# Denser, table-driven schedule for the row-by-row fetches on the SP and ACT queues, a later start of the close gather throttle, and a reordered vector step

A Trainium2 kernel in raw Bass, reviewed for correctness before it was run.

## The reference

~~~python
import numpy as np
import jax
import jax.numpy as jnp
def _softmax(x, axis=-1):
    return jax.nn.softmax(x, axis=axis)
def _gelu(x):
    return jax.nn.gelu(x, approximate=True)
def _silu(x):
    return jax.nn.silu(x)
def _sigmoid(x):
    return jax.nn.sigmoid(x)
def _layernorm(x, axis=-1, eps=1e-05):
    m = jnp.mean(x, axis=axis, keepdims=True)
    v = jnp.var(x, axis=axis, keepdims=True)
    return (x - m) / jnp.sqrt(v + eps)
def _scatter_add(tgt, idx, src, axis=0):
    return tgt.at[idx].add(src)
def _segment_sum(src, seg, n):
    return jax.ops.segment_sum(src, seg, n)
kernel_name = 'mk_gnn_resnorm_d1_gnn_r8_602edb'
def setup_inputs(seed: int=0):
    np.random.seed(seed)
    _w = jnp.asarray
    def _rec_inputs():
        import jax
        import jax.numpy as jnp
        _gk = jax.random.key(seed)
        x = -0.0003713 + 1 * jax.random.normal(jax.random.fold_in(_gk, 1), (6250, 128), jnp.float32)
        _s = jax.random.randint(jax.random.fold_in(_gk, 2), (50000,), 0, 6250, jnp.int32)
        _d = jax.random.randint(jax.random.fold_in(_gk, 3), (50000,), 0, 6250, jnp.int32)
        _loop = jnp.arange(6250, dtype=jnp.int32)
        src = jnp.concatenate([_s, _d, _loop])
        dst = jnp.concatenate([_d, _s, _loop])
        _o = jnp.argsort(dst, stable=True)
        src = src[_o]
        dst = dst[_o]
        edge_attr_64 = 0.000102155 + 1.00015 * jax.random.normal(jax.random.fold_in(_gk, 11), (106250, 64), jnp.float32)
        edge_weight = jax.random.uniform(jax.random.fold_in(_gk, 13), (106250,), jnp.float32, 0.0, 0.999999)
        return (x, src, dst, edge_attr_64, edge_weight)
    x, src, dst, edge_attr_64, edge_weight = _rec_inputs()
    def _L0_gnn_setup():
        import jax, jax.numpy as jnp
        import numpy as np
        N_NODES = 12500
        N_EDGES = 62500
        IN_CH = 128
        EDGE_CH = 64
        def _glorot(key, shape):
            fan_in, fan_out = (shape[0], shape[1])
            lim = (6.0 / (fan_in + fan_out)) ** 0.5
            return jax.random.uniform(key, shape, jnp.float32, -lim, lim)
        key = jax.random.key(seed)
        ks = jax.random.split(key, 14)
        x = jax.random.normal(ks[0], (N_NODES, IN_CH), jnp.float32)
        edge_index = jax.random.randint(ks[1], (2, N_EDGES), 0, N_NODES, jnp.int64)
        edge_attr = jax.random.normal(ks[2], (N_EDGES, EDGE_CH), jnp.float32)
        timestamps = jax.random.uniform(ks[3], (N_EDGES,), jnp.float32)
        We1 = _glorot(ks[4], (EDGE_CH, 2 * EDGE_CH))
        be1 = jnp.zeros((2 * EDGE_CH,), jnp.float32)
        We2 = _glorot(ks[5], (2 * EDGE_CH, IN_CH))
        be2 = jnp.zeros((IN_CH,), jnp.float32)
        Wt = _glorot(ks[6], (1, IN_CH))
        bt = jnp.zeros((IN_CH,), jnp.float32)
        Wn1 = _glorot(ks[7], (2 * IN_CH, IN_CH))
        bn1 = jnp.zeros((IN_CH,), jnp.float32)
        Wn2 = _glorot(ks[8], (IN_CH, IN_CH))
        bn2 = jnp.zeros((IN_CH,), jnp.float32)
        return {'x': x, 'edge_index': edge_index, 'edge_attr': edge_attr, 'timestamps': timestamps, 'We1': We1, 'be1': be1, 'We2': We2, 'be2': be2, 'Wt': Wt, 'bt': bt, 'Wn1': Wn1, 'bn1': bn1, 'Wn2': Wn2, 'bn2': bn2}
    _L0_gnn_all = _L0_gnn_setup()
    _L0_gnn_in = {k: v for k, v in _L0_gnn_all.items() if k in ('We1', 'be1', 'We2', 'be2', 'Wt', 'bt', 'Wn1', 'bn1', 'Wn2', 'bn2')}
    del _L0_gnn_all
    return {'x': x, 'src': src, 'dst': dst, 'edge_attr_64': edge_attr_64, 'edge_weight': edge_weight, 'L0_gnn_We1': _L0_gnn_in['We1'], 'L0_gnn_be1': _L0_gnn_in['be1'], 'L0_gnn_We2': _L0_gnn_in['We2'], 'L0_gnn_be2': _L0_gnn_in['be2'], 'L0_gnn_Wt': _L0_gnn_in['Wt'], 'L0_gnn_bt': _L0_gnn_in['bt'], 'L0_gnn_Wn1': _L0_gnn_in['Wn1'], 'L0_gnn_bn1': _L0_gnn_in['bn1'], 'L0_gnn_Wn2': _L0_gnn_in['Wn2'], 'L0_gnn_bn2': _L0_gnn_in['bn2']}
def reference(x, src, dst, edge_attr_64, edge_weight, L0_gnn_We1, L0_gnn_be1, L0_gnn_We2, L0_gnn_be2, L0_gnn_Wt, L0_gnn_bt, L0_gnn_Wn1, L0_gnn_bn1, L0_gnn_Wn2, L0_gnn_bn2):
    import jax
    import jax.numpy as jnp
    def _L0_gnn_ref(x, edge_index, edge_attr, timestamps, We1, be1, We2, be2, Wt, bt, Wn1, bn1, Wn2, bn2):
        import jax, jax.numpy as jnp
        import numpy as np
        N_NODES = 12500
        N_EDGES = 62500
        IN_CH = 128
        EDGE_CH = 64
        def _glorot(key, shape):
            fan_in, fan_out = (shape[0], shape[1])
            lim = (6.0 / (fan_in + fan_out)) ** 0.5
            return jax.random.uniform(key, shape, jnp.float32, -lim, lim)
        ts = timestamps[:, None]
        ef = jax.nn.relu(edge_attr @ We1 + be1) @ We2 + be2
        tw = jax.nn.sigmoid(ts @ Wt + bt)
        ef = ef * tw
        row, col = (edge_index[0], edge_index[1])
        combined = jnp.concatenate([x[row], ef], axis=1)
        msg = jax.nn.relu(combined @ Wn1 + bn1) @ Wn2 + bn2
        out = jax.ops.segment_sum(msg, col, num_segments=x.shape[0])
        return out + x
    edge_index = jnp.stack([src, dst])
    x = _layernorm(x + _L0_gnn_ref(x, edge_index, edge_attr_64, edge_weight, L0_gnn_We1, L0_gnn_be1, L0_gnn_We2, L0_gnn_be2, L0_gnn_Wt, L0_gnn_bt, L0_gnn_Wn1, L0_gnn_bn1, L0_gnn_Wn2, L0_gnn_bn2), axis=-1)
    return x
_drawn_inputs = setup_inputs
def setup_inputs(seed=0):
    import zlib
    import numpy as np
    out = dict(_drawn_inputs(seed))
    spreads = {'L0_gnn_be1': (0.0, 0.1),
     'L0_gnn_be2': (0.0, 0.1),
     'L0_gnn_bt': (0.0, 0.678),
     'L0_gnn_bn1': (0.0, 0.1),
     'L0_gnn_bn2': (0.0, 0.1)}
    factors = {'edge_weight': 8.0, 'L0_gnn_Wt': 7.903}
    for name, (base, spread) in spreads.items():
        noise = np.random.default_rng([zlib.crc32(name.encode()), seed]).standard_normal(out[name].shape)
        drawn = base * np.exp(spread * noise) if base else spread * noise
        out[name] = jnp.asarray(drawn.astype(out[name].dtype))
    for name, factor in factors.items():
        out[name] = (out[name] * factor).astype(out[name].dtype)
    return out
~~~

## The kernel before

This version passed the check below.

Parts that the change does not touch are left out, as marked.

~~~python
from contextlib import ExitStack
import concourse.bass as bass
from concourse import mybir
ALU = mybir.AluOpType
ACT = mybir.ActivationFunctionType
AX_X = mybir.AxisListType.X
F32 = mybir.dt.float32
BF16 = mybir.dt.bfloat16
I32 = mybir.dt.int32
DVE_ENGINE = mybir.EngineType.DVE
PE_ENGINE = mybir.EngineType.PE
ACT_ENGINE = mybir.EngineType.Activation
SP_ENGINE = mybir.EngineType.SP
P = 128
TILES = 4
GE = TILES * P
SG = 4
SE = SG * GE
W = 64
EPS = 1e-5
NEWTON = 3
NEWTON_START = 0x5f375a86
RSTD_STEPS = 3 + 3 * NEWTON
ROOT_BY = 8.0 / 3.0
BT = 4
XCH = 2
RING = 4
PAIR = 2
PE2 = PAIR * GE
EF_LAG, MSG_LAG, H_LAG, SUM_LAG, ADD_LAG, SUPER_LAG = 1, 2, 3, 3, 4, 6
RAW, RAW_BEFORE = 8, 4
ORDER = [0, 2, 1, 3]
SRC_AT = 7
W1, IDS = W + 1, 13
PART = (6, PAIR * TILES - 6)
CLOSE_FROM = 20
SPARE = range(8, 10)
FETCH_ROWS, FETCH_STEPS = 16, 8
FETCHED = list(range(14, 103, FETCH_STEPS))
ACT_ROWS, ACT_STEPS, ACT_FROM = 12, 11, 6
ACT_FETCHED = [p + (p in FETCHED) for p in range(ACT_FROM + ACT_STEPS, 102, ACT_STEPS)]
def gnn_kernel(nc, x, src, dst, edge_attr, edge_weight, We1, be1, We2, be2, Wt, bt, Wn1, bn1, Wn2, bn2, out):
    N, C = x.shape
    E, F = edge_attr.shape
    SUPERS = 1 + E // SE
    G = SUPERS * SG
    SHARED = SUPERS * SE - E
    PAIRS = G // PAIR
    BODY = 4
    SLOTS = PAIR * BODY
    TURNS = SUPERS // 2
    FIRST_TURN = -(-(SPARE.stop + MSG_LAG) // BODY)
    SPAN_TABLES = 4
    SUFFIX_STEPS = next(n for n in range(16) if 1 << n >= SUPERS)
    STEPS = PAIRS + SUPER_LAG - 1
    ROWS = [P, G - P]
    BN = BT * P
    FULL = N // BN
    LAST = N - FULL * BN
    BLOCKS = [(P, BT)] * FULL + [(LAST, 1)]
    CHUNKS = FULL // XCH
    JOBS = BLOCKS + [(P, BT)] * RAW_BEFORE
    ZERO = -(-(N + W) // len(BLOCKS))
    assert C == P and F == 64 and E % SE and SUPERS % 2 == 0 and P < G <= 2 * P
    assert FULL % XCH == 0 and 0 < LAST <= P and 0 < SHARED <= GE
    assert TILES * C == BT * C and BT * C == BN and RAW == 2 * SG == SLOTS and RAW_BEFORE == SG
    table = nc.dram_tensor("node_table", (N, C), F32).ap()
    spans_dram = nc.dram_tensor("spans_dram", (G, 2), I32).ap()
    with ExitStack() as ctx:
        def sb(name, shape, dt=F32):
            return ctx.enter_context(nc.sbuf_tensor(name, shape, dt))
        def psum(name, shape):
            return ctx.enter_context(nc.psum_tensor(name, shape, F32))
        def sem(name):
            return ctx.enter_context(nc.semaphore(name))
        ident = sb("ident", [P, P])
        window_ids = sb("window_ids", [P, W])
        split_ids = sb("split_ids", [P, W1 // IDS, IDS + 1])
        we1 = sb("we1", [P, C])
        we2 = sb("we2", [P, C])
# ... lines 81 to 84 left out
        bn2_all = sb("bn2_all", [P, C])
        x_sb = sb("x_sb", [P, len(BLOCKS), BT * C])
        staged_own = sb("staged_own", [P, 3, BT * C])
        raw_own = sb("raw_own", [P, RAW - RAW_BEFORE, GE])
# ... lines 89 to 211 left out
        def wait(eng, semaphore, value):
            if not (isinstance(value, int) and value <= 0):
                eng.wait_ge(semaphore, value)
        def wait_table(eng):
            for r, n in enumerate((RING, RING, len(BLOCKS) - 2 * RING)):
                eng.wait_ge(table_out[r], 16 * n)
        def live(i, k, lag):
            return not isinstance(i, int) or 0 <= i * BODY + k - lag < PAIRS
        def upto(n):
            return min(n, PAIRS) if isinstance(n, int) else n
        def super_at(i, k):
            return i * 2 + (k - SUPER_LAG) // 2
        def super_live(i, k):
            return k % 2 == 0 and (not isinstance(i, int) or 0 <= super_at(i, k) < SUPERS)
        def super_place(k):
            return (k - SUPER_LAG) * PAIR % SLOTS
# ... lines 228 to 268 left out
        STAGE, TILE, Y, SCALE, ROWS_AT = 0, 1, 3, 0, 1
# ... lines 270 to 286 left out
        def least_of(engine, g):
            return nc.values_load_multi_w_load_instructions(
                spans[0:1, bass.ds(g, PAIR), 0], engines=(engine,), min_val=0, max_val=N - 1,
                skip_runtime_bounds_check_because="the least of the group's nodes, which the inputs bound")[1]
        def numbers_of(engine, p, parts):
            g = p * PAIR + PAIR - 1
            return nc.values_load_multi_w_load_instructions(
                src_rows[g % P:g % P + 1, g // P, :].rearrange("a (j p) -> a j p", j=TILES)
                [:, ORDER[TILES - 1], parts.start:parts.stop], engines=(engine,), min_val=0, max_val=N - 1,
                skip_runtime_bounds_check_because="the edge's source node, which the inputs bound")[1]
        def rows_of(p):
            if p in SPARE:
                return raw_own[:, (p - SPARE.start) * PAIR:(p - SPARE.start + 1) * PAIR, :]
            at = (p if p < SPARE.start else p - len(SPARE)) % BODY * PAIR
            return gathered[:, at:at + PAIR, :]
        def landing(p, part):
            if p in SPARE:
                return spare_in[p - SPARE.start][part], 16 * PART[part]
            n = p if p < SPARE.start else p - len(SPARE)
            return gather_in[n % BODY][part], n // BODY * (16 * PART[part])
        def added_for(p):
            if p >= CLOSE_FROM:
                return p - 1
            if p in SPARE:
                return RAW_BEFORE // PAIR + p - SPARE.start + 1
            return max(p - (BODY - 1) - (len(SPARE) if p < SPARE.stop + BODY else 0), 0)
        def by_group(a):
            return [a[E - SE:E].rearrange("(g e) -> g e", e=GE),
# ... lines 315 to 324 left out
        N_WEIGHTS = len(loads_act) + len(loads_sp)
        @block.sync
        def _(sp):
# ... lines 328 to 330 left out
            def load_rows(tile, a, landed):
                last, first, second = by_group(a)
                for to, of in ((tile[0:SG, 0, :], last), (tile[SG:P, 0, :], first), (tile[0:ROWS[1], 1, :], second)):
                    sp.dma_start(to, of).then_inc(landed, 16)
            def edges_of(n):
# ... lines 336 to 346 left out
                             edge_weight[bass.ds(edges_of(n), PE2)].rearrange("(a e) -> a e", a=1).to_broadcast([P, PE2]))\
                    .then_inc(ew_in[n % BODY], 16)
            def load_raw_e(n, a, b):
                part = src[E - SE:E] if a < SG else src[0:SE]
                sp.dma_start(raw_e[:, a:b, :], part.rearrange("(g p j) -> p g j", p=P, j=TILES)
                             [:, a % SG:(b - 1) % SG + 1, :]).then_inc(raw_e_in[n], 16)
            load_raw_e(0, 0, 2)
            for c in range(CHUNKS):
                load_x(c)
                if c == 1:
                    load_raw_e(1, 2, 4)
                if c == 3:
                    load_raw_e(2, 4, 8)
                    load_rows(src_rows, src, src_in)
            sp.dma_start(x_sb[0:LAST, FULL, 0:C], x_last).then_inc(x_in[CHUNKS], 16)
            load_rows(dst_rows, dst, dst_in)
            for to, of in loads_sp:
                sp.dma_start(to, of).then_inc(weights_in, 16)
            for b, (rows, n) in enumerate(BLOCKS):
                sp.wait_ge(table_ready, b + 1)
                sp.dma_start(table_blocks[:, b, :] if b < FULL else table_last,
                             table_sb[b][0:rows, 0:n * C]).then_inc(table_out[min(b // RING, 2)], 16)
                if b == RING:
                    load_edges(0)
                    load_edges(1)
            load_weights_of(0)
            load_weights_of(1)
            sp.wait_ge(span_ready, 2)
            for r in range(2):
                sp.dma_start(spans_dram[r * P:r * P + ROWS[r], :], span_i[0:ROWS[r], r, :]).then_inc(span_out, 16)
            load_edges(2)
            load_edges(3)
            sp.wait_ge(span_out, 32)
            sp.dma_start(spans[:, :, :], spans_dram.rearrange("(a g) k -> a g k", a=1)).then_inc(spans_in, 16)
            for to, of in loads_late:
                sp.dma_start(to, of).then_inc(late_in, 16)
            load_weights_of(2)
            load_weights_of(3)
            def fetch_rows(n):
                f, at = divmod(n - (FETCHED[0] - FETCH_STEPS + 4), FETCH_STEPS)
                if not 0 <= f < len(FETCHED) or at * FETCH_ROWS >= P:
                    return
                if f == 0 and at == 0:
                    wait_table(sp)
                if at == 0 and f > 1:
                    sp.wait_ge(placed, f - 1)
                parts = range(at * FETCH_ROWS, min((at + 1) * FETCH_ROWS, P))
                rows = numbers_of(SP_ENGINE, FETCHED[f], parts)
                for part, row in zip(parts, rows):
                    sp.dma_start(fetched[part:part + 1, f % 2, :], table[bass.ds(row, 1), :])\
                        .then_inc(rows_in[f % 2], 16)
            for n in range(BODY, PAIRS):
                sp.wait_ge(eaT_ps, n - BODY + 1)
                load_edges(n)
                if n == BODY:
                    sp.wait_ge(src_in, 48)
                fetch_rows(n)
                sp.wait_ge(tw_ready, n - BODY + 1)
                load_weights_of(n)
            for n in range(PAIRS, FETCHED[-1] + 4):
                fetch_rows(n)
            sp.wait_ge(last.y_done, 1)
            sp.dma_start(out_last, x_sb[0:LAST, FULL, 0:C]).then_inc(y_out, 16)
        @block.gpsimd
        def _(pool):
            pool.memset(ident[:, :], 0.0).then_inc(ident_ready, 1)
            pool.wait_ge(ident_ready, 1)
            pool.affine_select(out=ident[:, :], in_=ident[:, :], compare_op=ALU.not_equal, fill=1.0,
                               base=0, pattern=[[-1, P]], channel_multiplier=1).then_inc(ident_ready, 1)
            pool.iota(window_ids[:, :], pattern=[[1, W]], base=0, channel_multiplier=0,
                      allow_small_or_imprecise_dtypes=True).then_inc(window_ids_ready, 1)
            pool.iota(split_ids[:, :, :], pattern=[[IDS, W1 // IDS], [1, IDS + 1]], base=0, channel_multiplier=0,
                      allow_small_or_imprecise_dtypes=True).then_inc(window_ids_ready, 1)
            pool.memset(eps_c[:, :], ROOT_BY * ROOT_BY * EPS).then_inc(zero_ready, 1)
            pool.memset(zero_c[:, :], 0.0).then_inc(zero_ready, 1)
            def gather_rows(to, rows, index, landed, by=16):
                pool.indirect_dma_start(to, None, rows, bass.IndirectOffsetOnAxis(index, 0)).then_inc(landed, by)
            for g in range(RAW):
                if g % 2 == 0 and g <= SG:
                    pool.wait_ge(raw_e_in[g // 2], 16)
                for t in range(TILES):
                    gather_rows(raw_rows[g][:, t * C:(t + 1) * C], x, raw_e[:, g, ORDER[t]:ORDER[t] + 1], raw_in[g])
            pool.wait_ge(src_e_ready, 2)
            wait_table(pool)
            for p in range(RAW // PAIR, PAIRS):
                if p >= RAW // PAIR + BODY:
                    pool.wait_ge(pre_ready, added_for(p))
                    pool.nop(nofuse=True)
                for q in range(PAIR):
                    for t in range(TILES):
                        if p in FETCHED + ACT_FETCHED and q * TILES + t == PAIR * TILES - 1:
                            continue
                        if p < PAIRS - 1:
# ... lines 440 to 442 left out
                        gather_rows(rows_of(p)[:, q, t * C:(t + 1) * C], table,
                                    src_e[:, p * PAIR + q, t:t + 1], landed,
                                    32 if p in FETCHED + ACT_FETCHED and q * TILES + t == PAIR * TILES - 2 else 16)
        @block.scalar
        def _(act):
            for to, of in loads_first:
                act.dma_start(to, of).then_inc(wn1_in, 16)
            for to, of in loads_act:
                act.dma_start(to, of).then_inc(weights_in, 16)
            act.wait_ge(zero_ready, 2)
            nc.scalar.activation(shift[:, 0:1], zero_c[:, :], ACT.Sigmoid).then_inc(full.y_done, 1)
            def zero_counts(b):
                at = slice(b * ZERO, min(N + W, (b + 1) * ZERO))
                nc.scalar.activation(counts[:, at], zero_c[:, :].to_broadcast([P, at.stop - at.start]), ACT.Copy)\
                    .then_inc(tables_zero, 1)
            for b, (rows, n) in enumerate(JOBS):
                act.wait_ge(xT_ps, b + 1)
                wait(act, table_ps, b - (RING - 1))
                nc.scalar.activation(xT[:, b % RING, 0:n, 0:rows],
                                     xT_banks[b % 2].rearrange("p (t n) -> p t n", t=BT)[:, 0:n, 0:rows],
                                     ACT.Copy).then_inc(xT_ready, 1)
                if b < len(BLOCKS):
                    zero_counts(b)
            act.wait_ge(weights_in, 16 * N_WEIGHTS)
            blocks = count_blocks(act, "act_blocks")
            act_staged = count_blocks(act, "act_staged")
            def copy_sums(g, k):
                act.wait_ge(sum_ps, g + 1)
                nc.scalar.activation(found[:, k % BODY, :, 0, :], pair_sums, ACT.Copy).then_inc(sums_ready, 1)
            def place_rows(p):
                act.wait_ge(pre_ready, p - (BODY - 1))
                to = rows_of(p)[:, PAIR - 1, (TILES - 1) * C:TILES * C]
                if p in FETCHED:
                    f = FETCHED.index(p)
                    act.wait_ge(rows_in[f % 2], (f // 2 + 1) * (16 * P))
                    nc.scalar.activation(to, fetched[:, f % 2, :], ACT.Copy).then_inc(placed, 1)
                else:
                    f = ACT_FETCHED.index(p)
                    act.wait_ge(act_rows_in[f % 2], (f // 2 + 1) * (16 * P))
                    nc.scalar.activation(to, act_fetched[:, f % 2, :], ACT.Copy).then_inc(act_placed, 1)
            def fetch_rows(s):
                f, at = divmod(s - ACT_FROM, ACT_STEPS)
                if not 0 <= f < len(ACT_FETCHED) or at * ACT_ROWS >= P:
                    return
                if f == 0 and at == 0:
                    act.wait_ge(src_in, 48)
                    wait_table(act)
                if at == 0 and f > 1:
                    act.wait_ge(act_placed, f - 1)
                parts = range(at * ACT_ROWS, min((at + 1) * ACT_ROWS, P))
                rows = numbers_of(ACT_ENGINE, ACT_FETCHED[f], parts)
                for part, row in zip(parts, rows):
                    act.dma_start(act_fetched[part:part + 1, f % 2, :], table[bass.ds(row, 1), :])\
                        .then_inc(act_rows_in[f % 2], 16)
            def relu(at):
                return nc.scalar.activation(at, at, ACT.Relu)
            def last_step(at):
                copy_sums(PAIRS - 2, PAIRS - 2)
                act.wait_ge(last_pre, 1)
                relu(h[:, at, :]).then_inc(last_h, 1)
                for t in range(TILES):
                    act.wait_ge(last_pre, 2 + t)
                    relu(h[:, at + 1, t * C:(t + 1) * C]).then_inc(last_h, 1)
            def copy_raw(n):
                act.wait_ge(raw_xT_ps, n + 1)
                nc.scalar.activation(raw_xT, raw_bank, ACT.Copy).then_inc(raw_xT_ready, 1)
            def step(i, k):
                s = i * BODY + k
                if s >= PAIRS + 2:
                    if s == PAIRS + 2:
                        last_step((PAIRS - 1) % BODY * PAIR)
                    return
                if live(i, k, ADD_LAG):
                    copy_sums(s - ADD_LAG, k - ADD_LAG)
                if TILE < k <= TILE + BT // 2 and 1 <= i < TURNS:
                    finish_one(act, blocks, low["now"], lambda b: copy_tiles((k - TILE - 1) * 2), False)
                if live(i, k, H_LAG):
                    g = s - H_LAG
                    at = g % BODY * PAIR
                    act.wait_ge(pre_ready, g + 1)
                    relu(h[:, at:at + PAIR, :].rearrange("p q e -> p (q e)")).then_inc(h_ready, 1)
                if s - 1 in FETCHED + ACT_FETCHED:
                    place_rows(s - 1)
                if live(i, k, 0):
                    act.wait_ge(eaT_ps, s + 1)
                    if s > BODY:
                        act.wait_ge(h1_ps, s - 1)
                    nc.scalar.activation(eaT[:, k % 2, :], psT[:, :], ACT.Copy).then_inc(eaT_ready, 1)
                if s < RAW - RAW_BEFORE - 1:
# ... lines 532 to 535 left out
                if s == 1:
                    act.wait_ge(table_out[1], 16 * RING)
                if live(i, k, 0):
                    if s < BODY:
                        for n in ([], [0], [1], [2, 3])[s]:
# ... lines 541 to 548 left out
            def weigh(s):
# ... lines 550 to 553 left out
                if s < RAW // PAIR:
                    to = to.rearrange("c (o q i p) -> c q o i p", o=2, q=PAIR, i=2)
                    of = of.rearrange("c q (p i o) -> c q o i p", i=2, o=2)
                    parts = [(to[:, q, :, :, :], of[:, q, :, :, :]) for q in range(PAIR)]
                else:
                    parts = [(to.rearrange("c (o m p) -> c o m p", o=2, p=P),
                              of.rearrange("c q (i o p) -> c o (q i) p", i=2, o=2))]
                for to, of in parts:
                    made = nc.scalar.activation(to, of, ACT.Sigmoid, bias=bt_c[:, :], scale=wt_c[:, :])
                made.then_inc(tw_ready, 1)
# ... lines 564 to 567 left out
            def copy_tiles(t):
                nc.scalar.activation(y_rows[:, t:t + 2, :].rearrange("p t c -> p (t c)"), y_ps, ACT.Copy)\
                    .then_inc(y_copied, 1)
            def make_rows(room, b, tiles):
                act.wait_ge(room.shift_ready, b + 1)
                act.nop(nofuse=True)
                for t in tiles:
                    nc.scalar.activation(room.x_at(b, t, 1).rearrange("p a c -> p (a c)"), room.y[:, t, :],
                                         ACT.Identity, bias=shift[:, t:t + 1], scale=rstd[:, t:t + 1])\
# ... lines 577 to 620 left out
        def _(pe):
            def transpose_ids(a, b):
                rows = ids_f[0:ROWS[b], a, b, :].rearrange("g (j p) -> g j p", j=TILES)
                for q, j in enumerate(ORDER):
                    mm = nc.tensor.transpose(ids_banks[a][b][:, q * P:q * P + ROWS[b]], rows[:, j, :],
                                             ident[0:ROWS[b], 0:ROWS[b]])
                if a == 1 and b == 0:
                    rows = ids_f[0:RAW, a, b, :].rearrange("g (p j) -> g j p", j=TILES)
                    for q, j in enumerate(ORDER):
                        mm = nc.tensor.transpose(ids_banks[a][b][:, q * P:q * P + RAW], rows[:, j, :],
                                                 ident[0:RAW, 0:RAW])
                mm.then_inc((src_ps, dst_ps)[a], 1)
            def transpose_x(b):
                rows, n = JOBS[b]
                if b >= len(BLOCKS):
                    pe.wait_ge(raw_in[b - len(BLOCKS)], 16 * TILES)
                elif b % XCH == 0:
                    pe.wait_ge(x_in[b // XCH], 16)
                wait(pe, xT_ready, b - 1)
                of = x_sb[0:rows, b, :] if b < len(BLOCKS) else raw_rows[b - len(BLOCKS)]
                for q in range(n):
                    mm = nc.tensor.transpose(xT_banks[b % 2][:, q * P:q * P + rows],
# ... lines 643 to 658 left out
            for b in range(2, 4):
                transpose_x(b)
            for b in range(2, len(JOBS)):
                if b + 2 < len(JOBS):
                    transpose_x(b + 2)
                multiply_x(b)
# ... lines 665 to 707 left out
            def step(i, k):
# ... lines 709 to 711 left out
                raw = isinstance(i, int) and i == 0
                if k == TILE and not (isinstance(i, int) and not 1 <= i < TURNS):
                    low["now"] = lowest_of(PE_ENGINE, i)
                if raw and k == 3:
                    raw_product(3)
                    pe.wait_ge(late_in, 32)
                if live(i, k, 0):
                    wait(pe, eaT_ready, s)
                    pe.wait_ge(ea_in[k], i * 16 + 16)
# ... lines 721 to 727 left out
                if raw and k == 0:
                    pe.wait_ge(dst_moved, 2)
                    pe.wait_ge(table_ready, len(JOBS) - 1)
                    for r in range(2):
                        transpose_ids(1, r)
                late_sums = isinstance(i, int) and s in (SUM_LAG, PAIRS + 1)
                if not late_sums:
                    sums_step(i, k, s)
                if live(i, k, MSG_LAG):
                    g = s - MSG_LAG
                    if isinstance(i, int) and g == PAIRS - 1:
                        pe.wait_ge(pre_ready, PAIRS - 1)
                    if raw and k == MSG_LAG:
                        pe.wait_ge(dst_e_ready, 2)
                    pe.wait_ge(efw_ready, g + 1)
# ... lines 743 to 766 left out
                if live(i, k, EF_LAG):
                    if raw and k == EF_LAG:
                        pe.wait_ge(table_ready, len(JOBS))
                        pe.wait_ge(h1_ready, 1)
                    if not raw:
# ... lines 772 to 814 left out
            def follow_gathers(s, part):
                p = s - MSG_LAG
                if isinstance(p, int) and RAW // PAIR <= p < PAIRS - 1:
                    landed, count = landing(p, part)
                    pe.wait_ge(landed, count)
            def raw_transposes(n):
                pe.wait_ge(raw_in[RAW_BEFORE + n], 16 * TILES)
# ... lines 822 to 864 left out
        def _(dve):
# ... lines 866 to 871 left out
            def find_spans(b):
                for n, op in enumerate((ALU.min, ALU.max)):
                    nc.vector.tensor_reduce(span_f[0:ROWS[b], b, n:n + 1], ids_f[0:ROWS[b], 1, b, :], AX_X, op)\
                        .then_inc(span_found, 1)
# ... lines 876 to 883 left out
            def add_bias_of(b):
                rows, n = JOBS[b]
                dve.wait_ge(table_ps, b + 1)
                add_bias(table_sb[b][0:rows, 0:n * C] if b < len(BLOCKS) else raw_rows[b - len(BLOCKS)],
                         table_banks[b % 4]).then_inc(table_ready, 1)
            def find_lowest():
# ... lines 890 to 897 left out
                nc.vector.tensor_reduce(least_from[:, 0, 0:SUPERS], spans[:, :, 0].rearrange("a (m g) -> a m g", g=SG),
                                        AX_X, ALU.min).then_inc(lowest_step, 1)
                dve.wait_ge(spans_ready, 2)
                nc.vector.tensor_reduce(widest_all[:, :], widest[:, :], AX_X, ALU.max).then_inc(spans_ready, 1)
                for n in range(SUFFIX_STEPS):
                    dve.wait_ge(lowest_step, n + 2)
                    nc.vector.tensor_tensor(least_from[:, (n + 1) % 2, 0:SUPERS], least_from[:, n % 2, 0:SUPERS],
                                            least_from[:, n % 2, 1 << n:(1 << n) + SUPERS], ALU.min)\
                        .then_inc(lowest_step, 1)
                dve.wait_ge(lowest_step, SUFFIX_STEPS + 2)
# ... lines 908 to 932 left out
            dve.wait_ge(wn1_in, 32)
            for b in range(len(JOBS)):
                add_bias_of(b)
                ids_part(b)
            dve.wait_ge(window_ids_ready, 2)
            dve.wait_ge(weights_in, 16 * N_WEIGHTS)
            dve.wait_ge(tables_zero, 1 + len(BLOCKS))
            windows = dve.alloc_register("dve_windows")
            dve.reg_mov(windows, 0)
# ... lines 942 to 945 left out
            def find_hits(to, dst_at):
                tiles = to.shape[1]
                return nc.vector.tensor_tensor(
                    to, window_ids[:, :].rearrange("p (a w) -> p a w", a=1).to_broadcast([P, tiles, W]),
                    dst_at.rearrange("p (t a) -> p t a", a=1).to_broadcast([P, tiles, W]), ALU.is_equal)
            def add_tiles(to, hot):
                return nc.vector.tensor_reduce(to, hot.rearrange("p t w -> p w t"), AX_X, ALU.add)
# ... lines 953 to 989 left out
            def hot(g, k, q):
                dst = dst_of(g * PAIR + q)
                for t in range(TILES):
                    made = nc.vector.tensor_scalar(
                        onehot[:, (k - MSG_LAG) % 2, q * TILES + t, :].rearrange("p (a b) -> p a b", b=IDS),
                        split_ids[:, :, 0:IDS], dst[:, t:t + 1], None, ALU.is_equal)
                made.then_inc(onehot_ready, 1)
            def hits(g, k):
                dve.wait_ge(onehot_ready, (g + 1) * PAIR)
                nc.vector.tensor_reduce(
                    found[:, (k - MSG_LAG) % BODY, :, 1, :],
                    onehot[:, (k - MSG_LAG) % 2, :, 0:W].rearrange("p (q t) w -> p q w t", q=PAIR), AX_X, ALU.add)\
                    .then_inc(hits_ready, 1)
            def second_layer(g, k):
# ... lines 1004 to 1008 left out
            def first_layer(g, k):
                dve.wait_ge(h1_ps, g + 1)
                nc.vector.tensor_scalar(h1[:, k % 2, :], psH[:, :, :].rearrange("p r e -> p (r e)"), be1_c[:, :], 0.0,
                                        ALU.add, ALU.max).then_inc(h1_ready, 1)
            def pre(g, i, k):
                place = (k - MSG_LAG) % BODY
                at = slice(place * PAIR, (place + 1) * PAIR)
                dve.wait_ge(msg_ps, g + 1)
                if isinstance(g, int) and g < RAW // PAIR:
                    rows = raw_pairs[g]
                    if g < RAW_BEFORE // PAIR:
                        dve.wait_ge(table_ready, len(BLOCKS) + (g + 1) * PAIR)
                    else:
                        dve.wait_ge(raw_ready, (g + 1) * PAIR - RAW_BEFORE)
                else:
                    slot = (place - len(SPARE)) % BODY * PAIR
                    rows = rows_of(g) if isinstance(g, int) else gathered[:, slot:slot + PAIR, :]
                    for part in range(2):
                        landed, count = (landing(g, part) if isinstance(g, int)
                                         else (gather_in[slot // PAIR][part], (i - 1) * (16 * PART[part])))
                        dve.wait_ge(landed, count)
                make_pre(h[:, at, :], psM[:, :, :], rows).then_inc(pre_ready, 1)
            def step(i, k):
# ... lines 1032 to 1035 left out
                    more_windows(super_at(i, k), s, widest_of(DVE_ENGINE, super_at(i, k)))
                    if isinstance(i, int) and super_at(i, k) == SUPERS - 1:
                        stage_first_counts()
                if isinstance(i, int) and s > PAIRS:
                    last_step(s)
                    return
                if live(i, k, ADD_LAG):
                    g = s - ADD_LAG
                    lows = ahead.pop(k) if k in ahead else least_of(DVE_ENGINE, g * PAIR)
                    dve.wait_ge(sums_ready, g + 1)
                    wait(dve, acc_added, g * PAIR)
                    add_found(lows[0], (k - ADD_LAG) % BODY, 0).then_inc(acc_added, 1)
                if live(i, k, MSG_LAG):
                    g = s - MSG_LAG
                    if isinstance(g, int) and g == 0:
                        dve.wait_ge(dst_e_ready, 2)
                    hot(g, k, 0)
                if live(i, k, ADD_LAG):
                    g = s - ADD_LAG
                    dve.wait_ge(acc_added, g * PAIR + 1)
                    add_found(lows[1], (k - ADD_LAG) % BODY, 1).then_inc(acc_added, 1)
                if live(i, k, MSG_LAG):
                    hot(s - MSG_LAG, k, 1)
                    hits(s - MSG_LAG, k)
                if isinstance(i, int) and s == PAIRS:
                    dve.wait_ge(sum_ps, PAIRS - 2)
                    for q in range(PAIR):
                        hot(PAIRS - 1, k + 1, q)
                    hits(PAIRS - 1, k + 1)
                    for n in range(PAIRS - 3, PAIRS):
                        last_lows[n] = least_of(DVE_ENGINE, n * PAIR)
                    second_layer(PAIRS - 1, k)
                    pre(PAIRS - 2, i, k)
                    return
                if isinstance(i, int) and s == 0:
                    for r in range(2):
                        dve.wait_ge(dst_ps, 1 + r)
                        spread(dst_e, 1, r, dst_e_ready)
                    add_raw_bias(0)
                if live(i, k, 0) and not (isinstance(i, int) and s < BODY):
                    first_layer(s, k)
                if live(i, k, MSG_LAG):
                    pre(s - MSG_LAG, i, k)
                if isinstance(i, int) and s == 2:
                    add_raw_bias(2)
                if live(i, k, EF_LAG):
                    if isinstance(i, int) and s < ADD_LAG:
                        dve.wait_ge(tw_ready, s - EF_LAG + 1)
                    second_layer(s - EF_LAG, k)
                if isinstance(i, int) and s == 1:
                    add_raw_bias(1)
                    find_lowest()
                if k < BODY - 1 and live(i, k + 1, ADD_LAG):
                    ahead[k + 1] = least_of(DVE_ENGINE, (s + 1 - ADD_LAG) * PAIR)
            last_lows = {}
            def last_step(s):
                at = (PAIRS - 1) % BODY * PAIR
                if s == PAIRS + 1:
                    g = s - ADD_LAG
                    dve.wait_ge(sums_ready, g + 1)
                    for q in range(PAIR):
                        dve.wait_ge(acc_added, g * PAIR + q)
                        add_found(last_lows[g][q], g % BODY, q).then_inc(acc_added, 1)
                    dve.wait_ge(hits_ready, PAIRS)
                    for n in range(2 * PAIR):
                        if n == 0:
                            dve.wait_ge(acc_added, (g + 1) * PAIR)
                        else:
                            dve.wait_ge(last_counted, n)
                        g, q = PAIRS - 2 + n // PAIR, n % PAIR
                        add_at(counts, last_lows[g][q], found[:, g % BODY, q, 1, :]).then_inc(last_counted, 1)
                    if not checked[DVE_ENGINE]:
                        stage_first_counts()
                    dve.wait_ge(msg_ps, PAIRS)
                    dve.wait_ge(last_gather_in[0], 16 * TILES)
                    make_pre(h[:, at, :], psM[:, 0, :], rows_of(PAIRS - 1)[:, 0, :]).then_inc(last_pre, 1)
                    for t in range(TILES // 2):
                        pre_tile(at + 1, t)
                if s == PAIRS + 2:
                    dve.wait_ge(sums_ready, PAIRS - 1)
                    for q in range(PAIR):
                        add_sums(PAIRS - 2, q, found[:, (PAIRS - 2) % BODY, q, 0, :])
# ... lines 1118 to 1216 left out
            def finish(i, k):
                if k == SCALE and not (isinstance(i, int) and not 2 <= i <= TURNS):
                    finish_one(dve, blocks, lowest_of(DVE_ENGINE, i - 1), block_scale, True)
                if k == STAGE and not (isinstance(i, int) and not 1 <= i < TURNS):
                    low["now"] = lowest_of(DVE_ENGINE, i)
                if k == Y and not (isinstance(i, int) and not 1 <= i < TURNS):
                    finish_one(dve, blocks, low["now"], block_y, False)
            def y_of(b):
# ... lines 1225 to 1282 left out
_INS = ['x', 'src', 'dst', 'edge_attr_64', 'edge_weight', 'L0_gnn_We1', 'L0_gnn_be1', 'L0_gnn_We2', 'L0_gnn_be2',
        'L0_gnn_Wt', 'L0_gnn_bt', 'L0_gnn_Wn1', 'L0_gnn_bn1', 'L0_gnn_Wn2', 'L0_gnn_bn2']
_OUT = ((6250, 128), 'float32')
def kernel(**inputs):
# ... lines 1287 to 1292 left out
    for name in _INS:
        a = _np.ascontiguousarray(inputs[name])
        arrays[f"in_{name}"] = a
        args.append(nc.dram_tensor(f"in_{name}", a.shape, _mybir.dt.from_np(a.dtype), kind="ExternalInput").ap())
    shape, dtype = _OUT
    args.append(nc.dram_tensor("out_y", shape, _mybir.dt.from_np(_np.dtype(dtype)), kind="ExternalOutput").ap())
# ... lines 1299 to 1302 left out
~~~

## The change

The kernel relieves the GpSimd gather queue by having SP and ACT fetch some 128-row tiles with plain one-row DMAs; ACT then copies each such tile into its gather slot. The change replaces the fixed rows-per-step arithmetic with explicit tables built by `row_steps`, so that more tiles move off the gather queue: 13 instead of 12 on SP, 9 instead of 8 on ACT. It also keeps gathers running further ahead until pair 40, and lets the vector engine run `pre` before `first_layer`, so that the message result is consumed sooner.

~~~diff
--- before.py
+++ after.py
@@ -32,14 +32,25 @@
 ORDER = [0, 2, 1, 3]
 SRC_AT = 7
 W1, IDS = W + 1, 13
 PART = (6, PAIR * TILES - 6)
-CLOSE_FROM = 20
+CLOSE_FROM = 40
 SPARE = range(8, 10)
-FETCH_ROWS, FETCH_STEPS = 16, 8
-FETCHED = list(range(14, 103, FETCH_STEPS))
-ACT_ROWS, ACT_STEPS, ACT_FROM = 12, 11, 6
-ACT_FETCHED = [p + (p in FETCHED) for p in range(ACT_FROM + ACT_STEPS, 102, ACT_STEPS)]
+def row_steps(first, tiles):
+    steps, ends = {}, []
+    for f, rows in enumerate(tiles):
+        for n, count in enumerate(rows):
+            at = sum(rows[:n])
+            steps[first + n] = (f, range(at, at + count))
+        first += len(rows)
+        ends.append(first)
+        assert sum(rows) == P
+    return steps, ends
+EVEN, DENSE = 8 * [16], 3 * [20, 16] + [20]
+FETCH_STEPS, FETCHED = row_steps(10, [EVEN] + 4 * [DENSE, DENSE, EVEN])
+FETCHED = [n + 4 - 8 for n in FETCHED]
+ACT_STEPS, ACT_FETCHED = row_steps(6, [16 * [8]] + 8 * [2 * [16, 12, 12, 12, 12]])
+ACT_FETCHED = [p + (p in FETCHED) for p in ACT_FETCHED]
 def gnn_kernel(nc, x, src, dst, edge_attr, edge_weight, We1, be1, We2, be2, Wt, bt, Wn1, bn1, Wn2, bn2, out):
     N, C = x.shape
     E, F = edge_attr.shape
     SUPERS = 1 + E // SE
@@ -382,16 +393,15 @@
                 sp.dma_start(to, of).then_inc(late_in, 16)
             load_weights_of(2)
             load_weights_of(3)
             def fetch_rows(n):
-                f, at = divmod(n - (FETCHED[0] - FETCH_STEPS + 4), FETCH_STEPS)
-                if not 0 <= f < len(FETCHED) or at * FETCH_ROWS >= P:
+                if n not in FETCH_STEPS:
                     return
-                if f == 0 and at == 0:
+                f, parts = FETCH_STEPS[n]
+                if f == 0 and parts.start == 0:
                     wait_table(sp)
-                if at == 0 and f > 1:
+                if parts.start == 0 and f > 1:
                     sp.wait_ge(placed, f - 1)
-                parts = range(at * FETCH_ROWS, min((at + 1) * FETCH_ROWS, P))
                 rows = numbers_of(SP_ENGINE, FETCHED[f], parts)
                 for part, row in zip(parts, rows):
                     sp.dma_start(fetched[part:part + 1, f % 2, :], table[bass.ds(row, 1), :])\
                         .then_inc(rows_in[f % 2], 16)
@@ -480,17 +490,16 @@
                     f = ACT_FETCHED.index(p)
                     act.wait_ge(act_rows_in[f % 2], (f // 2 + 1) * (16 * P))
                     nc.scalar.activation(to, act_fetched[:, f % 2, :], ACT.Copy).then_inc(act_placed, 1)
             def fetch_rows(s):
-                f, at = divmod(s - ACT_FROM, ACT_STEPS)
-                if not 0 <= f < len(ACT_FETCHED) or at * ACT_ROWS >= P:
+                if s not in ACT_STEPS:
                     return
-                if f == 0 and at == 0:
+                f, parts = ACT_STEPS[s]
+                if f == 0 and parts.start == 0:
                     act.wait_ge(src_in, 48)
                     wait_table(act)
-                if at == 0 and f > 1:
+                if parts.start == 0 and f > 1:
                     act.wait_ge(act_placed, f - 1)
-                parts = range(at * ACT_ROWS, min((at + 1) * ACT_ROWS, P))
                 rows = numbers_of(ACT_ENGINE, ACT_FETCHED[f], parts)
                 for part, row in zip(parts, rows):
                     act.dma_start(act_fetched[part:part + 1, f % 2, :], table[bass.ds(row, 1), :])\
                         .then_inc(act_rows_in[f % 2], 16)
@@ -1071,12 +1080,12 @@
                     for r in range(2):
                         dve.wait_ge(dst_ps, 1 + r)
                         spread(dst_e, 1, r, dst_e_ready)
                     add_raw_bias(0)
+                if live(i, k, MSG_LAG):
+                    pre(s - MSG_LAG, i, k)
                 if live(i, k, 0) and not (isinstance(i, int) and s < BODY):
                     first_layer(s, k)
-                if live(i, k, MSG_LAG):
-                    pre(s - MSG_LAG, i, k)
                 if isinstance(i, int) and s == 2:
                     add_raw_bias(2)
                 if live(i, k, EF_LAG):
                     if isinstance(i, int) and s < ADD_LAG:
~~~

## The check

The check is the build for the chip, then a run in the instruction-level simulator with its race detector on. The run must end, and the outputs must be finite and agree with the reference within bounds. The ways it can end:

A. it passes
B. a data race: two accesses to the same memory (SBUF, PSUM or DRAM) that nothing orders, a PSUM bank conflict among them
C. a semaphore race: a wait that different increments can meet, or an increment or clear that is not ordered with a wait and can change what the wait sees
D. deadlock or hang: instructions wait on each other for ever, whether the build finds the cycle, the simulator stops, or the run times out
E. NaN or inf turns up in an output or on the way
F. wrong values: finite, but they differ from the reference by more than the check allows
G. a read of memory that was never written or still holds another tile's data, or an access out of bounds
H. the build refuses the kernel: no space, an operand or instruction that the hardware rules do not allow, or a check of the builder such as low-precision accumulation
I. the chip stops the program with an error

## The review, before the run

Constants: E = 106250, so SUPERS = 52, G = 208, PAIRS = 104, BODY = 4, MSG_LAG = 2, and the last pair is 103.

**SP table.** Tiles have 8, then four times (7, 7, 8) steps from step 10. The ends are 18, 25, 32, 40, ..., 98, 106. `FETCHED` is 14, 21, 28, 36, 43, 50, 58, 65, 72, 80, 87, 94, 102.
- Every tile sums to 128 rows, which is asserted.
- The last step is 105, inside `range(PAIRS, FETCHED[-1] + 4)`.
- `rows_in[0]` gets seven tiles, and the last wait is 7 * 2048. These agree.
- Buffer reuse is held by `sp.wait_ge(placed, f - 1)`, which refers to a place about ten steps back. No cycle.

**ACT table.** 16 steps, then eight tiles of 10, from step 6. The ends are 22, 32, ..., 92, 102. The bump `p + (p in FETCHED)` moves 72 to 73 and 102 to 103. `ACT_FETCHED` therefore ends in 103, which is PAIRS - 1. The old ranges stopped at 103 and 102, so neither list could reach the last pair.

**The last pair.** It has its own path. GpSimd branches on `if p < PAIRS - 1:`, and the vector engine waits on `last_gather_in[0]` for `16 * TILES`, the four tiles of group q = 0. It then handles the second group tile by tile with `pre_tile(at + 1, t)`, and ACT follows with `last_pre, 2 + t`.

The list index and the per-tile calls point to one semaphore per tile of q = 1, each awaited for 16. With 103 in the list, GpSimd skips the gather where `q * TILES + t == PAIR * TILES - 1`. It adds 32 to the semaphore of the tile before. That substitution balances in `landing`, whose second part is two tiles on one semaphore (32 = 2 * 16).

With per-tile semaphores, tile 2 gets 32 and tile 3 gets nothing. `pre_tile` for t = 3 would wait for ever, then ACT on `last_pre`, then the tail. If the hidden lines instead group two or four tiles on one semaphore, the count holds. The data would be ordered too: `place_rows(103)` runs in ACT step 104, before the `copy_sums(101)` that the vector engine awaits in step 105.

**Reordered vector step.** `pre(s-2)` needs msg(s-2), which needs `efw_ready >= s-1` from the step before, so no visible wait makes a cycle. PE's use of h1(s-1) in step s comes after the same `efw_ready` wait. `second_layer(s-2)` still follows `first_layer(s-1)` in the vector queue, so that implied order survives. `second_layer` still follows `pre`, so the reuse of `efw` is unchanged. Safe as far as the shown lines go.

**Placed rows against `pre`.** `pre(p)` is in vector step p + 2, after `sums_ready >= p - 1`. That increment comes from ACT step p + 2, behind the place in step p + 1. Safe.

**CLOSE_FROM = 40.** Pairs 20 to 39 now wait for `pre_ready >= p - 3`, so the slot's former user p - 4 has been read and its landing wait has passed. Pairs 14 to 19 already used this rule. Safe.

**Overlaps.** The two lists share no pair and none is below 10. Two fetch buffers per engine are guarded by `placed` and `act_placed`.

**Indices.** For p = 103, g = 207, which is row 79 of the 80 in the second block. In bounds.

**Registers.** One load now brings 20 row numbers on SP (was 16) and 16 on ACT (was 12). A limit is not visible; small risk.

**Numerics.** The same rows are added; nothing changes.

Least trust: the unbounded `ACT_FETCHED`, whose last entry lands on the specially handled last pair.

Chances: A 0.25, B 0.05, C 0.03, D 0.58, E 0.01, F 0.02, G 0.02, H 0.04, I 0.00

Forecast: D

## The result

The version failed with a semaphore race.

~~~text
SemaphoreRace: DVE (I-41767) waits for semaphore $157 last_gather_in3 >= 16, which can be met part-way through Pool (I-14912) (incremented it to 32): on hardware the wait may pass before all of it has landed.
~~~

## The repair

A later version passed the same check. Against the failing version:

~~~diff
--- before.py
+++ after.py
@@ -42,19 +42,19 @@
             at = sum(rows[:n])
             steps[first + n] = (f, range(at, at + count))
         first += len(rows)
         ends.append(first)
         assert sum(rows) == P
     return steps, ends
 EVEN, DENSE = 8 * [16], 3 * [20, 16] + [20]
 FETCH_STEPS, FETCHED = row_steps(10, [EVEN] + 4 * [DENSE, DENSE, EVEN])
 FETCHED = [n + 4 - 8 for n in FETCHED]
-ACT_STEPS, ACT_FETCHED = row_steps(6, [16 * [8]] + 8 * [2 * [16, 12, 12, 12, 12]])
+ACT_STEPS, ACT_FETCHED = row_steps(5, [16 * [8]] + 8 * [2 * [16, 12, 12, 12, 12]])
 ACT_FETCHED = [p + (p in FETCHED) for p in ACT_FETCHED]
 def gnn_kernel(nc, x, src, dst, edge_attr, edge_weight, We1, be1, We2, be2, Wt, bt, Wn1, bn1, Wn2, bn2, out):
     N, C = x.shape
     E, F = edge_attr.shape
     SUPERS = 1 + E // SE
     G = SUPERS * SG
     SHARED = SUPERS * SE - E
     PAIRS = G // PAIR
     BODY = 4
~~~

## Why

The fault lies in how `ACT_FETCHED` is built:

`ACT_STEPS, ACT_FETCHED = row_steps(6, [16 * [8]] + 8 * [2 * [16, 12, 12, 12, 12]])`

`ACT_FETCHED = [p + (p in FETCHED) for p in ACT_FETCHED]`

The first tile takes 16 steps from step 6 and ends at 22. Eight tiles of 10 steps follow, so the ends are 22, 32, ..., 92, 102. `FETCHED` contains 72 and 102, so the second line moves 72 to 73 and 102 to 103. With 104 pairs, 103 is `PAIRS - 1`, the last pair, which has its own path. In the version before, the ACT list ended at 95 (94 was in the SP list and was moved on) and the SP list at 102.

In the GpSimd loop the last pair now meets both fetch conditions. The gather of tile 7 is skipped by `q * TILES + t == PAIR * TILES - 1`. The gather of tile 6 is given `32 if p in FETCHED + ACT_FETCHED and q * TILES + t == PAIR * TILES - 2 else 16`.

For other pairs this is sound. The second part of the landing holds tiles 6 and 7 on one semaphore, and `landing` waits for `16 * PART[part]`, where `PART[1]` is 2, so for multiples of 32. One increment of 32 stands in for two of 16, and every wait falls on the end of an increment.

The last pair is counted differently. The vector engine waits on `last_gather_in[0]` for `16 * TILES` for group 0, and handles group 1 tile by tile with `pre_tile(at + 1, t)`. The body of `pre_tile` and the choice of semaphore are left out, but the message supplies them. A DVE wait on `last_gather_in3` asks for 16, while one Pool instruction raises that semaphore to 32. The only shown gather that adds 32 is tile 6, which is group 1, t = 2. That fits index 1 + t, one semaphore per tile. The value 16 lies in the middle of a single DMA's increment, so the wait can pass before the whole gather has landed. That is the race reported.

By the same reading the semaphore of t = 3 would get nothing, because its gather was skipped, and a wait on it could never be met. No run shows this. The check stopped at the wait for t = 2.

The repair changes one argument, `row_steps(6, ...)` to `row_steps(5, ...)`. The ends become 21, 31, ..., 91, 101. Only 21 is in `FETCHED` and moves to 22, so the list ends at 101 and 103 is in neither list. All eight tiles of the last pair are then gathered with 16 each, and each per-tile wait of 16 asks for a full increment.

This is a cure for these numbers, not a silencing: the mismatched increment no longer exists. It does not guard the place, since the GpSimd condition still accepts the last pair if a list reaches it. An assert that `PAIRS - 1` is in neither list would guard it (not run).

The denser SP table, `CLOSE_FROM = 40`, the larger row batches and the move of `pre` before `first_layer` are all unchanged in the passing version. None of them is the fault by itself; the SP table's part is its entry 102, which the version before also had and which here moved ACT's 102 to 103.

## On a chip

It can do harm on a chip: the Trainium skill's "DMA: Bandwidth & Descriptors" says that for an increment that is a larger multiple of 16 Pool adds the excess, and that only the full count means all data has landed, so a wait for 16 out of 32 can pass while tile 6 of the last pair is still stale. If tile 7's semaphore is awaited as the code suggests, the program would then also hang there; that part rests on the code and was not run.

## The review in hindsight

The review found the cause. It computed that `ACT_FETCHED` ends in 103, recognised the last pair's separate path, inferred one semaphore per tile, and wrote: "With per-tile semaphores, tile 2 gets 32 and tile 3 gets nothing." It named that list as the place deserving least trust. It chose D where the result was C.

The step that fell short is the next sentence, whose hang no run refutes: "`pre_tile` for t = 3 would wait for ever". It took up the missing increment and passed over the doubled one. The paragraph before it says each tile is awaited for 16, so a wait for 16 stood against one DMA that adds 32. That is a wait which can be met part-way through an increment, and it belongs to t = 2, the tile before the one that would hang.

The review had already explained why 32 is harmless in `landing`, where the wait is also a multiple of 32. Asking the same question of a wait for 16 would have shown the race before any run. C was given 0.03.

Its findings on the vector step order, `CLOSE_FROM`, the SP table and the row loads agree with the repair, which left all of them alone and passed.

## What to carry to other kernels

When a schedule turns from a formula with a bound into a table, compute the last entry, any bump included, and ask whether it reaches a first or last trip that has its own path. When one DMA carries the increment for two, check every wait on that semaphore: a wait for 16 against a single increment of 32 can pass before the data has landed. If a fault leaves both a doubled and a missing increment, look at which wait comes first, because that can decide what is reported.
